# A change to a kernel

A Trainium2 kernel in raw Bass. Each change is traced through the code before it is run; then its result is given, and at the end why.

## The inputs

The reference program's inputs, by name, type and shape:

~~~text
L0_attn_x: float32 [1, 2048, 512]
L0_attn_Wq: float32 [512, 512]
L0_attn_Wk: float32 [128, 512]
L0_attn_Wv: float32 [128, 512]
L0_attn_Wo: float32 [512, 512]
L0_ffn_router_w: float32 [512, 64]
L0_ffn_router_bias: float32 [64]
L0_ffn_wg: float32 [64, 512, 128]
L0_ffn_wu: float32 [64, 512, 128]
L0_ffn_wd: float32 [64, 128, 512]
L0_ffn_swg: float32 [2, 512, 512]
L0_ffn_swu: float32 [2, 512, 512]
L0_ffn_swd: float32 [2, 512, 512]
L0_c: float32 [1, 512]
L0_wmod: float32 [512, 3072]
~~~

## The kernel

This version passes the check below. Parts that the changes do not touch are left out, as marked.

~~~python
from contextlib import ExitStack
import concourse.bass as bass
# ... lines 3 to 8 stand in the diff
ACT = mybir.ActivationFunctionType
AX = mybir.AxisListType
P = 128
T, C = 2048, 512
NT = T // P
KC = C // P
HS, NH, NKV = 32, 16, 4
# ... lines 16 to 18 left out
E, F, TOPK = 64, 128, 4
SH, HC = 2, 4
MAXT = 128
# ... lines 22 to 25 left out
GROUPS = 4
GT = T // GROUPS
# ... lines 28 to 30 left out
class Chain:
    def __init__(self, eng, sem, base=0):
        self.eng, self.sem, self.base, self.n = eng, sem, base, 0
    def step(self, ins):
        ins.then_inc(self.sem, 1)
        self.n += 1
    def last(self):
        self.eng.wait_ge(self.sem, self.base + self.n)
def wait(eng, sem, value):
    if not (isinstance(value, int) and value <= 0):
        eng.wait_ge(sem, value)
# ... lines 42 to 61 left out
def build_kernel(nc, x, Wq, Wk, Wv, Wo, router_w, router_bias, wg, wu, wd, swg, swu, swd, cvec, wmod, out):
    stack = ExitStack()
    with stack:
        def sb(name, shape, dt=F32, ctx=stack):
            return ctx.enter_context(nc.sbuf_tensor(name, shape, dt))
        def ps(name, shape, dt=F32, ctx=stack):
            return ctx.enter_context(nc.psum_tensor(name, shape, dt))
        def sem(name):
            return stack.enter_context(nc.semaphore(name))
        x_t = x.rearrange("b (t p) c -> p (b t) c", p=P)
        out_t = out.rearrange("b (t p) c -> p (b t) c", p=P)
# ... lines 73 to 85 stand in the diff
        tile_expert = nc.dram_tensor("tile_expert", [1, P], I32, kind="Internal").ap()
        eid_row = sb("eid_row", [1, P], I32)
        end_row = sb("end_row", [1, E], I32)
        pairs = sb("pairs", [1, 1], I32)
        s_tile_expert = sem("s_tile_expert")
        s_held = {name: sem("s_held_" + name) for name in ("DVE", "Pool", "SP", "Activation")}
        s_ident = sem("s_ident")
        s_in = [sem(f"s_in{i}") for i in range(10)]
        s_stacked = [sem(f"s_stacked{i}") for i in range(GROUPS)]
# ... lines 95 to 100 stand in the diff
            K4 = A("K4", [P, NKV, T], BF16)
            rw = A("rw", [P, KC, E])
            rbias = A("rbias", [P, E])
            QT = A("QT", [P, GROUPS, 2, NKV, GT], BF16)
            KT = A("KT", [P, GROUPS, 2, GT], BF16)
            with ExitStack() as pro:
                prologue(nc, pro, sb, ps, sem, locals())
            with ExitStack() as mid:
                attention(nc, mid, sb, ps, sem, locals())
        with ExitStack() as tail:
            shared_experts(nc, tail, sb, ps, sem, locals())
        with ExitStack() as tail:
            routed_experts(nc, tail, sb, ps, sem, locals())
        with ExitStack() as tail:
            finish(nc, tail, sb, sem, locals())
def prologue(nc, ctx, sb, ps, sem, g):
    X, V, Q4, K4, WoT = (g[k] for k in ("X", "V", "Q4", "K4", "WoT"))
    QT, KT = g["QT"], g["KT"]
    ident, ones = g["ident"], g["ones"]
    s_in = g["s_in"]
    B = lambda name, shape, dt=F32: sb(name, shape, dt, ctx)
# ... lines 122 to 133 left out
    room = Q4[:].rearrange("p h t -> p (h t)").bitcast(F32)
    wm = room[:, 0:6 * KC * C].rearrange("p (r k s n) -> p r k s n", r=3, k=KC, s=2)
    Wqo = room[:, 6 * KC * C:8 * KC * C].rearrange("p (s o c) -> p s o c", s=2, o=KC)
    room = K4[:].rearrange("p h t -> p (h t)").bitcast(F32)
# ... lines 138 to 140 left out
    s_c, s_sc, s_scb, s_mod, s_modc, s_wt, s_wtc, s_dve, s_xh, s_tr, s_hT, s_q, s_k, s_v, s_hi, s_lo, s_vc, s_ln = (
        sem("p_" + n) for n in ("c", "sc", "scb", "mod", "modc", "wt", "wtc", "dve", "xh", "tr", "hT", "q", "k", "v",
                                "hi", "lo", "vc", "ln"))
    s_wm = [sem(f"p_wm{i}") for i in range(3)]
# ... lines 145 to 165 left out
    with nc.Block() as block:
        @block.sync
        def _(sp):
# ... lines 169 to 174 left out
            for i in range(4):
                sp.dma_start(X[:, XQ * i:XQ * (i + 1)], g["x_t"][:, XQ * i:XQ * (i + 1)]).then_inc(s_in[3 + i], 16)
# ... lines 177 to 182 left out
            sp.dma_start(g["rbias"][:], g["router_bias"].rearrange("(a e) -> a e", a=1).broadcast_to([P, E])).then_inc(s_in[9], 16)
# ... lines 184 to 191 left out
        def _(pool):
# ... lines 193 to 195 left out
            pool.affine_select(out=ident[:], in_=ident[:], compare_op=ALU.not_equal, fill=1.0, base=0,
                               pattern=[[-1, P]], channel_multiplier=1).then_inc(g["s_ident"], 1)
        @block.scalar
        def _(act):
            act.wait_ge(s_c, 16)
            act.activation(sc[:], cT[:], ACT.Silu).then_inc(s_sc, 1)
            for n in range(TURNS):
                act.wait_ge(s_wt, n + 1)
                if n < KC:
                    dst = WqT[:, n]
                elif n < KC + 2:
                    dst = WkvT[:, n - KC].rearrange("p k o -> p (k o)")
                else:
                    dst = WoT[:, n - KC - 2]
# ... lines 210 to 233 left out
        def _(dve):
# ... lines 235 to 281 left out
            dve.tensor_copy(g["sb_row"][:], psV[1][:]).then_inc(s_modc, 1)
            dve.wait_ge(s_mod, 5)
            dve.tensor_scalar(g["cb1_row"][:], psK[0][:], 1.0, None, ALU.add).then_inc(s_modc, 1)
# ... lines 285 to 358 left out
def stack_group(sp, g, q):
    tok = slice(q * T // GROUPS, (q + 1) * T // GROUPS)
    for j in range(HPG):
        for r in range(4):
            rows, dst = slice(j * HS, (j + 1) * HS), slice(r * HS, (r + 1) * HS)
            sp.dma_start(g["Q4"][dst, j::HPG, tok], g["QT"][rows, q, r // 2]).then_inc(g["s_stacked"][q], 16)
            sp.dma_start(g["K4"][dst, j, tok], g["KT"][rows, q, r % 2]).then_inc(g["s_stacked"][q], 16)
def attention(nc, ctx, sb, ps, sem, g):
    X, V, Q4, K4, WoT = (g[k] for k in ("X", "V", "Q4", "K4", "WoT"))
    ident, LG = g["ident"], g["LG"]
    B = lambda name, shape, dt=F32: sb(name, shape, dt, ctx)
# ... lines 370 to 373 left out
    room = g["QT"][:].rearrange("p q r h n -> p (q r h n)").bitcast(F32)
    S = B("S", [P, 8, SW])
    den = B("den", [P, 8])
    nm = B("nm", [P, 8])
    PT = room[:, 0:2 * HPG * KW].rearrange("p (s j n) -> p s j n", s=2, j=HPG)
    yT, t1, xh, h2, h2t = (room[:, 2 * HPG * KW + i * C:2 * HPG * KW + (i + 1) * C] for i in range(5))
    yT, h2t = yT.rearrange("p (u n) -> p u n", u=NKV), h2t.rearrange("p (k n) -> p k n", k=KC)
    skP = B("skP", [P, 2, HPG * SINK])
    skT = B("skT", [HPG * SINK, P])
    Vs = B("Vs", [HPG * SINK, NKV, P])
# ... lines 384 to 390 stand in the diff
    rstd = B("rstd2", [P, 1])
    rt = B("rt2", [P, 2])
    v8 = B("v8", [P, 8])
    i8 = B("i8", [P, 8], U32)
    lgb = B("lgb", [P, E])
    psS = [ps(f"psS{i}", [P, C], F32, ctx) for i in range(2)]
    psT = [ps(f"psTa{i}", [P, C], F32, ctx) for i in range(2)]
    psO = ps("psO", [P, C], F32, ctx)
    psA = ps("psA", [P, C], F32, ctx)
    psX = ps("psX", [P, C], F32, ctx)
    psL = ps("psL", [P, E], F32, ctx)
    (s_mask, s_vs, s_vcur, s_scores, s_masked, s_exp, s_turned, s_copied_a, s_copied_d, s_sinkw, s_sinkt, s_sinkc,
     s_rb, s_pv, s_yu, s_y, s_part, s_proj, s_res, s_x1, s_st, s_xh, s_scaled, s_h2, s_h2w, s_h2t, s_h2c, s_h2tw,
     s_logit, s_lgread, s_top) = (sem("a_" + n) for n in (
# ... lines 405 to 427 left out
    with nc.Block() as block:
        @block.sync
        def _(sp):
            stack_group(sp, g, GROUPS - 1)
            sp.wait_ge(s_vs, 1)
            for j in range(HPG):
                sp.dma_start(Vs[j * SINK:(j + 1) * SINK, :, j * HS:(j + 1) * HS],
                             V[0:SINK, 0, :].rearrange("p (g d) -> p g d", g=NKV)).then_inc(s_vs, 16)
# ... lines 436 to 444 stand in the diff
            pool.memset(Vs[:], 0.0).then_inc(s_vs, 1)
            pool.memset(mask[:], 0.0).then_inc(s_mask, 1)
            pool.wait_ge(s_mask, 1)
            def keep(m, lo, n, base, step, mult):
                pool.affine_select(out=mask[:, m, lo:lo + n], in_=mask[:, m, lo:lo + n], compare_op=ALU.is_ge,
                                   fill=-NEG, base=base, pattern=[[step, n]], channel_multiplier=mult).then_inc(s_mask, 1)
# ... lines 451 to 458 left out
            def slot(qt, n):
                j, u = n % HPG, n // HPG
                if n == 2 and tile_in(qt, 0):
# ... lines 462 to 464 left out
                    pool.tensor_copy(Vc[:, 0:w], V[:, bass.ds(qt - (w - 1), w)]).then_inc(s_vcur, 1)
# ... lines 466 to 473 left out
                if n == 8 and tile_in(qt, 1):
                    Xr = X[:, bass.ds(qt - 1, 1)].rearrange("p a c -> p (a c)")
                    wait(pool, s_res, qt)
                    pool.tensor_tensor(Xr, Xr, t1[:], ALU.add).then_inc(s_x1, 1)
                if n == 15 and tile_in(qt, 1):
                    wait(pool, s_xh, qt)
                    pool.tensor_tensor(xh[:], xh[:], g["cb1_row"][:], ALU.mult).then_inc(s_scaled, 1)
# ... lines 481 to 483 left out
                    pool.tensor_tensor(h2[:], xh[:], g["sb_row"][:], ALU.add).then_inc(s_h2, 1)
# ... lines 485 to 604 left out
        def _(dve):
            def masked(qt, n):
# ... lines 607 to 614 left out
                dve.tensor_tensor_reduce(S[:, n % 8, 0:w], psS[n % 2][:, 0:w], mask[:, m, 0:w], 1.0, 3e38,
                                         ALU.add, ALU.min, nm[:, n % 8:n % 8 + 1]).then_inc(s_masked, 1)
# ... lines 617 to 621 left out
            STEPS = 14
            def step(ins):
                ins.then_inc(s_st, 1)
            def since(qt, k):
                wait(dve, s_st, (qt - 1) * STEPS + k)
            def norm_steps(qt, n):
# ... lines 628 to 650 left out
                if n == 14:
                    since(qt, 14)
                    wait(dve, s_h2, qt - 1)
                    dve.tensor_scalar(xh[:], X[:, bass.ds(qt - 1, 1)].rearrange("p a c -> p (a c)"), mv[:, 0:1], y,
                                      ALU.subtract, ALU.mult).then_inc(s_xh, 1)
            def top_steps(qt, n):
# ... lines 657 to 662 left out
                if n == 10:
                    wait(dve, s_lgread, qt - 1)
                    dve.tensor_tensor(lgb[:], lg, g["rbias"][:], ALU.add).then_inc(s_top, 1)
# ... lines 666 to 675 left out
                    dve.tensor_copy(g["EIDX"][:, bass.ds(qt - 2, 1)].rearrange("p a c -> p (a c)"), i8[:])
            def slot(qt, n):
# ... lines 678 to 681 left out
                if j == 0 and tile_in(qt, back):
# ... lines 683 to 686 left out
                    dve.reciprocal(rden[:, v % 2], den[:, b:b + HPG]).then_inc(s_rden, 1)
# ... lines 688 to 691 left out
                if j == 0 and tile_in(qt, back):
                    wait(dve, s_rden, G + 1)
                    dve.tensor_copy(RB[:, v % 2], rden[:, v % 2].unsqueeze(2).broadcast_to([P, HPG, HS])).then_inc(s_rb, 1)
# ... lines 695 to 699 left out
                if j == 3 and tile_in(qt, back):
# ... lines 701 to 703 left out
                    dve.tensor_tensor(yT[:, v, :], yU[:, v % 2, :], psO[:, P:2 * P], ALU.mult).then_inc(s_y, 1)
                if n == 6 and tile_in(qt, 1):
                    wait(dve, s_part, qt * U)
                    wait(dve, s_x1, qt - 1)
                    dve.tensor_tensor(t1[:], psA[:], g["ga_row"][:], ALU.mult).then_inc(s_res, 1)
                if tile_in(qt, 1):
                    norm_steps(qt, n)
                if tile_in(qt, 2):
                    top_steps(qt, n)
            dve.wait_ge(s_mask, 8)
            dve.wait_ge(g["s_in"][9], 16)
            for n in range(M_AHEAD):
# ... lines 716 to 747 stand in the diff
    cnt_i = B("cnt_i", [P, E], I32)
    tiles = B("tiles", [P, E])
# ... lines 750 to 759 stand in the diff
    posf = B("posf", [P, NT, TOPK])
    eid_f = B("eid_f", [P, 1])
    eid_i = B("eid_i", [P, 1], I32)
# ... lines 763 to 815 stand in the diff
                    pe.wait_ge(s_cnt, 1)
                    pe.wait_ge(s_bef, 2)
                    pe.matmul(psR[0][:, 0:E], g["ones"][:], MP[:, NT, :], start=True, stop=True).then_inc(s_rank, 1)
                if m == RANK_AT:
                    for h in (1, 0):
                        if h == 0:
                            pe.wait_ge(s_seen, 1)
                        t = slice(h * NT // 2, (h + 1) * NT // 2)
# ... lines 824 to 831 stand in the diff
                    for k in range(TOPK):
                        for half in range(2):
                            ins = pe.matmul(psR[1][:, 0:P], place[:, t % 2, k], token[:, t % 2, half, k],
# ... lines 835 to 882 stand in the diff
                if m < 2:
                    for k in (2 * m, 2 * m + 1):
                        ch.step(dve.tensor_tensor(OH[:, :, k, :], iota_e[:, 0:E].unsqueeze(1).broadcast_to([P, NT, E]),
                                                  EIDX[:, :, k:k + 1].broadcast_to([P, NT, E]), ALU.is_equal))
                if m == 2:
                    ch.last()
                    ch.step(dve.tensor_tensor(M[:], OH[:, :, 0, :], OH[:, :, 1, :], ALU.add))
                    for k in range(2, TOPK):
                        ch.last()
                        ch.step(dve.tensor_tensor(M[:], M[:], OH[:, :, k, :], ALU.add))
                if m == 3:
                    for t in range(NT):
                        ch.last()
                        ins = dve.tensor_tensor(MP[:, t + 1, :], MP[:, t, :], M[:, t, :], ALU.add)
# ... lines 897 to 908 stand in the diff
                    ch.last()
                    dve.tensor_tensor(lk[:], lk[:], mxk[:].unsqueeze(2).broadcast_to([P, NT, TOPK]), ALU.subtract).then_inc(s_lk, 1)
                if m == 9:
                    dve.wait_ge(s_ek, 1)
                    ch.step(dve.tensor_reduce(sumk[:], lk[:], AX.X, ALU.add))
                    ch.last()
                    ch.step(dve.reciprocal(sumk[:], sumk[:]))
                    ch.last()
                    ch.step(dve.tensor_tensor(GATE[:], lk[:], sumk[:].unsqueeze(2).broadcast_to([P, NT, TOPK]), ALU.mult))
                if m == 8:
                    dve.wait_ge(s_rank, 1)
                    dve.tensor_scalar(cnt_i[:], psR[0][:, 0:E], 1.0, float(P - 1), ALU.max, ALU.add).then_inc(s_seen, 1)
# ... lines 921 to 933 left out
                if m == 10:
# ... lines 935 to 938 left out
                    ch.last()
                    dve.tensor_scalar(eid_i[:], eid_f[:], float(E - 1), None, ALU.min).then_inc(s_eid, 1)
                if m == 11:
                    dve.wait_ge(s_rank, 3)
                    for h in range(2):
                        t = slice(h * NT // 2, (h + 1) * NT // 2)
                        ins = dve.tensor_tensor(R[:, t, :], psR[h][:].rearrange("p (t e) -> p t e", e=E),
                                                base[:].unsqueeze(1).broadcast_to([P, NT // 2, E]), ALU.add)
                        if h == 0:
# ... lines 948 to 960 stand in the diff
                    ch.last()
                    ch.step(dve.tensor_scalar(slot_i[:, 0], POSI[:], 7, None, ALU.arith_shift_right))
# ... lines 963 to 974 stand in the diff
                    if t >= 2:
                        dve.wait_ge(s_table, t - 1)
                    columns = iota_e[:].unsqueeze(1).broadcast_to([P, TOPK, P])
                    dve.tensor_tensor(place[:, t % 2], columns,
                                      slot_f[:, 1, t, :].unsqueeze(2).broadcast_to([P, TOPK, P]), ALU.is_equal)
                    ch.step(dve.tensor_tensor(where[:, t % 2], columns,
                                              slot_f[:, 0, t, :].unsqueeze(2).broadcast_to([P, TOPK, P]), ALU.is_equal))
# ... lines 982 to 1021 stand in the diff
    DEEP = 4
    ident = g["ident"]
    W = B("W", [P, RING, 2, KC, F])
    WD = B("rWD", [P, RING, C])
    XT = B("rX", [P, DEEP, C + E])
    weight = B("weight", [P, 2])
    xT = B("rxT", [P, 2, KC, P])
    sg = B("rsg", [P, 2, F])
    hid = B("rhid", [P, 2, F])
# ... lines 1031 to 1035 left out
    psY = [ps(f"rpY{i}", [P, C], F32, ctx) for i in range(2)]
    s_w = [sem(f"r_w{i}") for i in range(RING)]
    s_x = [sem(f"r_x{i}") for i in range(DEEP)]
# ... lines 1039 to 1041 left out
    s_added = [sem(f"r_added{i}") for i in range(2)]
    s_ends, s_tok, s_to, s_weight = (sem("r_" + n) for n in ("ends", "tok", "to", "weight"))
    s_wready, s_tr, s_xt, s_gu, s_silu, s_h, s_ht, s_hc, s_down, s_y = (
        sem("r_" + n) for n in ("wready", "tr", "xt", "gu", "silu", "h", "ht", "hc", "down", "y"))
    wg_v = g["wg"].rearrange("e (p k) f -> e p (k f)", k=KC)
    wu_v = g["wu"].rearrange("e (p k) f -> e p (k f)", k=KC)
# ... lines 1048 to 1068 left out
    with nc.Block() as block:
        @block.sync
        def _(sp):
            def load(i, b):
                e = i * RING + b
                if not (isinstance(i, int) and i == 0):
                    sp.wait_ge(s_down, sp.value_load(ends[0:1, b:b + 1], min_val=1, max_val=MAXT))
                one = bass.ds(e, 1)
                sp.dma_start(W[:, b, 0].rearrange("p k f -> p (k f)"), wg_v[one].rearrange("a p n -> (a p) n")).then_inc(s_w[b], 16)
                sp.dma_start(W[:, b, 1].rearrange("p k f -> p (k f)"), wu_v[one].rearrange("a p n -> (a p) n")).then_inc(s_w[b], 16)
                sp.dma_start(WD[:, b], g["wd"][one].rearrange("a p n -> (a p) n")).then_inc(s_w[b], 16)
            def landed(i, b):
                sp.wait_ge(s_w[b], 48 * (i + 1))
# ... lines 1082 to 1087 left out
            with sp.Fori(1, E // RING) as i:
                sp.dma_start(ends[:], g["end_row"][0:1, bass.ds((i - 1) * RING, RING)]).then_inc(s_ends, 16)
# ... lines 1090 to 1100 left out
        def _(pool):
            def gather(t, r):
# ... lines 1103 to 1105 left out
                pool.tensor_copy(tok[:, r:r + 1], g["TOKI"][:, bass.ds(t, 1)]).then_inc(s_tok, 1)
                pool.wait_ge(s_tok, t + 1)
                hold(pool, g)
                pool.indirect_dma_start(out=XT[:, r], out_offset=None, in_=g["h2_rows"].rearrange("t p c -> (t p) c"),
                                        in_offset=bass.IndirectOffsetOnAxis(ap=tok[:, r:r + 1], axis=0)).then_inc(s_x[r], 16)
            def scatter(h, r):
# ... lines 1112 to 1115 left out
                pool.tensor_copy(to[:, b:b + 1], g["TOKI"][:, bass.ds(t, 1)]).then_inc(s_to, 1)
# ... lines 1117 to 1119 left out
                pool.indirect_dma_start(out=g["total"][b].rearrange("t p c -> (t p) c"),
                                        out_offset=bass.IndirectOffsetOnAxis(ap=to[:, b:b + 1], axis=0),
                                        in_=Y[:, r], in_offset=None, compute_op=ALU.add).then_inc(s_added[b], 16)
            def step(h, r):
                t = h * 2 + r % 2
                if not (isinstance(h, int) and t < 3):
                    scatter(h - 2 + r % 2, (r + 1) % DEEP)
                gather(t + DEEP, r)
# ... lines 1128 to 1140 left out
        def _(pe):
# ... lines 1142 to 1160 left out
            def hidden(t, b):
                pe.wait_ge(s_h, t + 1)
                wait(pe, s_hc, t)
                pe.transpose(psH[:], hid[:, b], ident[:]).then_inc(s_ht, 1)
            def down(t, b, e):
                pe.wait_ge(s_hc, t + 1)
                wait(pe, s_y, t - 1)
                pe.matmul(psY[b][:], hT[:, b], WD[:, bass.ds(e % RING, 1)].rearrange("p a n -> p (a n)"),
                          start=True, stop=True).then_inc(s_down, 1)
            def step(h, r):
                b = r % 2
                t = h * 2 + b
                if b == 0:
                    e1 = None if isinstance(h, int) and t == 0 else expert(t - 1)
                    e2 = None if isinstance(h, int) and t == 0 else expert(t - 2)
                else:
                    e1, e2 = experts["next"], experts["last"]
                rows(t, r)
                if e2 is not None:
                    hidden(t - 2, b)
                if e1 is not None:
                    gate_up(t - 1, 1 - b, e1)
                if b == 0:
                    experts["next"], experts["last"] = expert(t), e1
                if e2 is not None:
                    down(t - 2, b, e2)
# ... lines 1187 to 1196 left out
        def _(act):
            def rows(t, b):
                act.wait_ge(s_tr, t + 1)
                wait(act, s_gu, t - 1)
                act.activation(xT[:, b].rearrange("p k n -> p (k n)"), psX[b][:], ACT.Copy).then_inc(s_xt, 1)
            def silu(t, b):
                act.wait_ge(s_gu, t + 1)
                wait(act, s_h, t - 1)
                act.activation(sg[:, b], psGU[b][:, 0, :], ACT.Silu).then_inc(s_silu, 1)
            def step(h, r):
                b = r % 2
                t = h * 2 + b
                rows(t, b)
                if not (isinstance(h, int) and t == 0):
                    silu(t - 1, 1 - b)
# ... lines 1212 to 1215 left out
        def _(dve):
            def weights(t, r):
# ... lines 1218 to 1221 left out
                dve.tensor_copy(weight[:, b:b + 1], XT[:, r, bass.ds(C + e, 1)]).then_inc(s_weight, 1)
            def mult(t, b):
                dve.wait_ge(s_silu, t + 1)
                wait(dve, s_ht, t - 1)
                dve.wait_ge(s_weight, t + 1)
                dve.scalar_tensor_tensor(out=hid[:, b], in0=sg[:, b], scalar=weight[:, b:b + 1], in1=psGU[b][:, 1, :],
                                         op0=ALU.mult, op1=ALU.mult).then_inc(s_h, 1)
            def hidden(t, b):
                dve.wait_ge(s_ht, t + 1)
                wait(dve, s_down, t - 1)
                dve.tensor_copy(hT[:, b], psH[:]).then_inc(s_hc, 1)
            def output(h, r):
                b = r % 2
                dve.wait_ge(s_down, h * 2 + b + 1)
                wait(dve, s_added[b], 16 * (h - 1))
                dve.tensor_tensor(Y[:, r], psY[b][:], g["gb_row"][:], ALU.mult).then_inc(s_y, 1)
            def step(h, r):
                b = r % 2
                t = h * 2 + b
                weights(t, r)
                if not (isinstance(h, int) and h == 0):
                    hidden(t - 2, b)
                if not (isinstance(h, int) and t == 0):
                    mult(t - 1, 1 - b)
                if not (isinstance(h, int) and h == 0):
                    output(h - 1, (r + 2) % DEEP)
            def drain(pairs, r):
                T2 = pairs * 2
                hidden(T2 - 2, 0)
                mult(T2 - 1, 1)
                output(pairs - 1, (r + 2) % DEEP)
                hidden(T2 - 1, 1)
                output(pairs - 1, (r + 3) % DEEP)
            sweep(dve, step, drain)
# ... lines 1256 to 1262 stand in the diff
    with nc.Block() as block:
        def totals(eng, parts):
            for i in parts:
                t = slice(i * n, (i + 1) * n)
                for dst, src in ((X, g["total"][0]), (T1, g["total"][1])):
                    eng.dma_start(dst[:, t], src[t].rearrange("t p c -> p t c")).then_inc(s_totals[i], 16)
        @block.sync
# ... lines 1270 to 1272 left out
        def _(dve):
            for i in range(PARTS):
                t = slice(i * n, (i + 1) * n)
                dve.wait_ge(s_totals[i], 32)
                dve.tensor_tensor(X[:, t], X[:, t], T1[:, t], ALU.add).then_inc(s_sum, 1)
        @block.scalar
        def _(act):
            for i in range(PARTS):
                t = slice(i * n, (i + 1) * n)
                act.wait_ge(s_sum, i + 1)
                act.dma_start(g["out_t"][:, t], X[:, t]).then_inc(s_out, 16)
            act.wait_ge(s_out, 16 * PARTS)
# ... lines 1285 to 1305 left out
~~~

## The check

Each version is built for the chip and then run in the instruction-level simulator with its race detector on. The run must end, and the outputs must be finite and agree with the reference within bounds. A version can fail by a data race, a semaphore race, a deadlock, NaN or inf, wrong values, a read of memory that it has not written, or a refusal by the build. The simulator fills memory that was never written with NaN and refuses most reads of bytes that still belong to an earlier tile. The race detector takes semaphore waits and drains, with what follows from them, as order. Queue order serves between TensorE's matmuls and transposes, except in the row-tile case below; on another engine it does not order a compute instruction's write after an earlier compute instruction's read, whatever the distance. It also counts as data races, when nothing orders them, two engines on one PSUM bank and 32-partition quadrant, reads included; two matmuls from different row tiles of one tiling mode into one bank and quadrant; and two Pool instructions in which different Q7 cores both read or both write the same 16 partitions, the cores being counted from each operand's start partition. A wait on an engine's compute instruction covers its earlier compute instructions. Most reads of SBUF or PSUM bytes last written under another tensor's name are refused, padding included.

## Change 1, to the kernel above

~~~diff
--- before.py
+++ after.py
@@ -3,6 +3,7 @@
 from concourse import mybir
 F32 = mybir.dt.float32
 BF16 = mybir.dt.bfloat16
+F32R = mybir.dt.float32r
 I32 = mybir.dt.int32
 U32 = mybir.dt.uint32
 ALU = mybir.AluOpType
@@ -73,13 +74,9 @@
         h2_rows = nc.dram_tensor("h2_rows", [NT + 1, P, C + E], F32, kind="Internal").ap()
         h2t_cols = nc.dram_tensor("h2t_cols", [NT, P, KC, P], F32, kind="Internal").ap()
         total = [nc.dram_tensor(f"total{i}", [NT + 1, P, C], F32, kind="Internal").ap() for i in range(2)]
-        X = sb("X", [P, NT, C])
         ident = sb("ident", [P, P])
         ones = sb("ones", [P, P])
-        ga_row = sb("ga_row", [P, C])
         gb_row = sb("gb_row", [P, C])
-        cb1_row = sb("cb1_row", [P, C])
-        sb_row = sb("sb_row", [P, C])
         LG = sb("LG", [P, NT, E])
         EIDX = sb("EIDX", [P, NT, 8])
         TOKI = sb("TOKI", [P, MAXT + AHEAD_TILES], I32)
@@ -95,6 +92,10 @@
         attn = ExitStack()
         with attn:
             A = lambda name, shape, dt=F32: sb(name, shape, dt, attn)
+            X = A("X", [P, NT, C])
+            ga_row = A("ga_row", [P, C])
+            cb1_row = A("cb1_row", [P, C])
+            sb_row = A("sb_row", [P, C])
             WoT = A("WoT", [P, KC, C])
             V = A("V", [P, NT, P])
             Q4 = A("Q4", [P, NH, T], BF16)
@@ -384,7 +385,7 @@
     Vc = B("Vc", [P, WT, P])
     RB = B("RB", [P, 2, HPG, HS])
     rden = B("rden", [P, 2, HPG])
-    s_rden = sem("a_rden")
+    s_rden, s_xw = sem("a_rden"), sem("a_xw")
     yU = B("yU", [P, 2, P])
     stats = B("stats2", [P, 6])
     mv = B("mv2", [P, 2])
@@ -436,9 +437,12 @@
             with sp.Fori(0, NT) as i:
                 sp.wait_ge(s_h2, i + 1)
                 sp.dma_start(g["h2_rows"][bass.ds(i, 1), :, 0:C].rearrange("a p c -> (a p) c"), h2[:]).then_inc(s_h2w, 16)
+                sp.dma_start(g["total"][0][bass.ds(i, 1)].rearrange("a p c -> (a p) c"),
+                             X[:, bass.ds(i, 1)].rearrange("p a c -> p (a c)")).then_inc(s_xw, 16)
                 sp.wait_ge(s_h2c, i + 1)
                 sp.dma_start(g["h2t_cols"][bass.ds(i, 1)].rearrange("a p k n -> p (a k) n"), h2t[:]).then_inc(s_h2tw, 16)
             sp.wait_ge(s_h2w, 16 * NT)
+            sp.wait_ge(s_xw, 16 * NT)
             sp.wait_ge(s_h2tw, 16 * NT)
         @block.gpsimd
         def _(pool):
@@ -716,32 +720,42 @@
                 masked(0, n)
             sweep(dve, slot)
 def shared_experts(nc, ctx, sb, ps, sem, g):
-    X, LG, EIDX = (g[k] for k in ("X", "LG", "EIDX"))
+    LG, EIDX = g["LG"], g["EIDX"]
     B = lambda name, shape, dt=F32: sb(name, shape, dt, ctx)
     GT = 4
     NG = NT // GT
     NCH = SH * HC
     STEPS = NG * NCH
-    WG = B("WG", [P, SH, KC, HC * P])
-    WU = B("WU", [P, SH, KC, HC * P])
-    WD = B("WD", [P, SH, HC, C])
-    HT = B("HT", [P, 2, GT, KC, P])
-    sg = B("sg", [P, 2, C])
-    hid = B("hid", [P, NCH, C])
-    tmp = B("tmp", [P, 2, C])
+    WG = B("WG", [P, 2, SH, KC, HC * P], F32R)
+    WU = B("WU", [P, 2, SH, KC, HC * P], F32R)
+    WD = B("WD", [P, 2, SH, HC, C], F32R)
+    HT = B("HT", [P, 2, GT, KC, P], F32R)
+    hid = B("hid", [P, 2, NCH, C], F32R)
+    HTin = B("HTin", [P, GT, KC, P])
+    work = B("work", [P, 4, C])
+    sg = work[:, 0:2]
+    tmp = work[:, 2:4]
+    PARTS = ((0, 0), (0, 1), (1, 0))
+    room = B("room", [P, 2560])
+    whole = lambda w, part, s: w[:, part, s].rearrange("p k n -> p (k n)")
+    rows_at, room_at = HTin[:].rearrange("p t k n -> p (t k n)"), room[:, 0:HC * C]
+    pieces = [(WG, 0, room_at), (WU, 0, work[:].rearrange("p s n -> p (s n)")), (WG, 1, rows_at),
+              (WU, 1, room_at), (WD, 0, rows_at), (WD, 1, room_at)]
     psG = [ps(f"psG{i}", [P, C], F32, ctx) for i in range(2)]
     psU = [ps(f"psU{i}", [P, C], F32, ctx) for i in range(2)]
     psY = [ps(f"psY{i}", [P, C], F32, ctx) for i in range(2)]
-    s_w = [sem(f"h_w{i}") for i in range(3)]
-    s_ht = [sem(f"h_ht{i}") for i in range(2)]
-    s_gate, s_up, s_silu, s_hid, s_down, s_add, s_t = (sem("h_" + n) for n in ("gate", "up", "silu", "hid", "down", "add", "t"))
-    iota_i = B("iota_i", [P, P], I32)
+    s_w = [sem(f"h_w{i}") for i in range(6)]
+    s_whi, s_wlo_d, s_wlo_p, s_ht, s_hthi, s_htlo, s_hhi, s_hlo = (
+        sem("h_" + n) for n in ("whi", "wlo_d", "wlo_p", "ht", "hthi", "htlo", "hhi", "hlo"))
+    s_stored = [sem(f"h_stored{i}") for i in range(2)]
+    s_gate, s_up, s_silu, s_hid, s_down, s_add = (sem("h_" + n) for n in ("gate", "up", "silu", "hid", "down", "add"))
+    PR = B("PR", [P, NT, E])
+    iota_i = PR[:, 0:P // E].rearrange("p t e -> p (t e)").bitcast(I32)
     iota_e = B("iota_e", [P, P])
     iota_pi = B("iota_pi", [P, 1], I32)
     iota_p = B("iota_p", [P, 1])
     before = B("before", [P, P])
-    OH = B("OH", [P, NT, TOPK, E])
-    PR = B("PR", [P, NT, TOPK, E])
+    OH = B("OH", [P, NT, TOPK, E], BF16)
     M = B("M", [P, NT, E])
     MP = B("MP", [P, NT + 1, E])
     R = B("R", [P, NT, E])
@@ -750,10 +764,10 @@
     incl = B("incl", [P, E])
     base = B("base", [P, E])
     GATE = B("GATE", [P, NT, TOPK])
-    DG = B("DG", [P, NT, E])
+    DG = R
     POSI = B("POSI", [P, NT, TOPK], I32)
-    empty = B("empty", [P, P])
-    zeros = B("zeros", [P, C + E])
+    empty = PR[:, 0:P // E].rearrange("p t e -> p (t e)")
+    zeros = M[:].rearrange("p t e -> p (t e)")[:, 0:C + E]
     lk = B("lk", [P, NT, TOPK])
     mxk = B("mxk", [P, NT])
     sumk = B("sumk", [P, NT])
@@ -763,53 +777,72 @@
     cmp_e = B("cmp_e", [P, E])
     slot_i = B("slot_i", [P, 2, NT, TOPK], I32)
     slot_f = B("slot_f", [P, 2, NT, TOPK])
-    place = B("place", [P, 2, TOPK, P], BF16)
-    where = B("where", [P, 2, TOPK, P])
-    token = B("token", [P, 2, 2, TOPK, P], BF16)
+    place = room[:, 0:512].bitcast(BF16).rearrange("p (b k n) -> p b k n", b=2, k=TOPK)
+    where = room[:, 512:1536].rearrange("p (b k n) -> p b k n", b=2, k=TOPK)
+    token = room[:, 1536:2560].bitcast(BF16).rearrange("p (b s k n) -> p b s k n", b=2, s=2, k=TOPK)
     psR = [ps(f"psR{i}", [P, C], F32, ctx) for i in range(2)]
-    s_zero, s_pad, s_dense, s_dstored, s_total = (sem("d_" + n) for n in ("zero", "pad", "dense", "dstored", "total"))
+    s_zero, s_pad, s_dense, s_dstored = (sem("d_" + n) for n in ("zero", "pad", "dense", "dstored"))
     s_iota, s_bef, s_cnt, s_rank, s_d, s_lk, s_ek, s_eid, s_seen, s_place, s_table, s_toks = (
         sem("d_" + n) for n in ("iota", "bef", "cnt", "rank", "d", "lk", "ek", "eid", "seen", "place", "table", "toks"))
     COUNT_AT, RANK_AT, TABLE_AT = 5, 8, 16
     with nc.Block() as block:
         @block.sync
         def _(sp):
-            sp.dma_start(WG[:], g["swg"].rearrange("s (p k) h -> p s k h", k=KC)).then_inc(s_w[0], 16)
-            sp.dma_start(WU[:], g["swu"].rearrange("s (p k) h -> p s k h", k=KC)).then_inc(s_w[1], 16)
-            for n in range(NG):
-                if n >= 2:
-                    sp.wait_ge(s_up, NCH * (n - 1))
-                for t in range(GT):
-                    sp.dma_start(HT[:, n % 2, t], g["h2t_cols"][n * GT + t]).then_inc(s_ht[n % 2], 16)
-                if n == 0:
-                    sp.dma_start(WD[:], g["swd"].rearrange("s (c p) n -> p s c n", p=P)).then_inc(s_w[2], 16)
+            def rows_in(n):
+                if n:
+                    sp.wait_ge(s_hthi, n)
+                    sp.wait_ge(s_htlo, n)
+                sp.dma_start(HTin[:], g["h2t_cols"][n * GT:(n + 1) * GT].rearrange("t p k n -> p t k n")).then_inc(s_ht, 16)
+            def weights_in(i, src, *split):
+                for sem_, value in split:
+                    sp.wait_ge(sem_, value)
+                sp.dma_start(pieces[i][2].rearrange("p (k n) -> p k n", k=KC), src).then_inc(s_w[i], 16)
+            wg_v = g["swg"].rearrange("s (p k) h -> s p k h", k=KC)
+            wu_v = g["swu"].rearrange("s (p k) h -> s p k h", k=KC)
+            wd_v = g["swd"].rearrange("s (c p) n -> s p c n", p=P)
+            rows_in(0)
+            weights_in(0, wg_v[0])
+            weights_in(1, wu_v[0])
+            weights_in(2, wg_v[1], (s_hthi, 1), (s_htlo, 1))
+            weights_in(3, wu_v[1], (s_whi, 1), (s_wlo_d, 1))
+            weights_in(4, wd_v[0], (s_whi, 3), (s_wlo_d, 2))
+            weights_in(5, wd_v[1], (s_whi, 4), (s_wlo_p, 2))
+            sp.wait_ge(s_whi, 5)
+            sp.wait_ge(s_wlo_p, 3)
+            rows_in(1)
             sp.wait_ge(s_eid, 1)
             sp.dma_start(g["tile_expert"].rearrange("a p -> p a"), eid_i[:]).then_inc(g["s_tile_expert"], 16)
             sp.wait_ge(g["s_tile_expert"], 16)
             sp.dma_start(g["eid_row"][:], g["tile_expert"]).then_inc(g["s_tile_expert"], 16)
             sp.wait_ge(g["s_tile_expert"], 32)
+            rows_in(2)
             sp.wait_ge(s_dense, 1)
             sp.dma_start(g["h2_rows"][0:NT, :, C:].rearrange("t p e -> p t e"), DG[:]).then_inc(s_dstored, 16)
             sp.wait_ge(s_zero, 1)
-            sp.dma_start(g["h2_rows"][NT], zeros[:]).then_inc(s_pad, 16)
+            sp.dma_start(g["h2_rows"][NT], zeros).then_inc(s_pad, 16)
             sp.dma_start(g["total"][0][NT], zeros[:, 0:C]).then_inc(s_pad, 16)
-            for t in range(NT + 1):
-                sp.dma_start(g["total"][1][t], zeros[:, 0:C]).then_inc(s_pad, 16)
-            sp.wait_ge(s_pad, 16 * (NT + 3))
+            sp.dma_start(g["total"][1][NT], zeros[:, 0:C]).then_inc(s_pad, 16)
+            sp.wait_ge(s_pad, 16 * 3)
             sp.wait_ge(s_dstored, 16)
+            for n in range(3, NG):
+                rows_in(n)
         @block.tensor
         def _(pe):
-            pe.wait_ge(s_w[0], 16)
-            pe.wait_ge(s_w[1], 16)
             def up(n, c):
                 i = n * NCH + c
-                for w, bank, done in ((WG, psG, s_gate), (WU, psU, s_up)):
+                s = c // HC
+                for w, bank, done, split in ((WG, psG, s_gate, s_wlo_d), (WU, psU, s_up, s_wlo_p)):
                     if i >= 2:
                         pe.wait_ge(s_hid, i - 1)
+                    if n == 0 and c % HC == 0:
+                        pe.wait_ge(s_whi, 2 * s + (1 if w is WG else 2))
+                        pe.wait_ge(split, s + 1)
                     for k in range(KC):
-                        ins = pe.matmul(bank[i % 2][:].rearrange("p (t n) -> p t n", t=GT),
-                                        w[:, c // HC, k, (c % HC) * P:(c % HC + 1) * P],
-                                        HT[:, n % 2, :, k, :], start=(k == 0), stop=(k == KC - 1))
+                        for a, b in PARTS:
+                            ins = pe.matmul(bank[i % 2][:].rearrange("p (t n) -> p t n", t=GT),
+                                            w[:, a, s, k, (c % HC) * P:(c % HC + 1) * P],
+                                            HT[:, b, :, k, :], start=(k == 0 and a + b == 0),
+                                            stop=(k == KC - 1 and a == 1))
                     ins.then_inc(done, 1)
             def dispatch_step(m):
                 if m == COUNT_AT:
@@ -824,8 +857,8 @@
                         bank = psR[h][:].rearrange("p (t e) -> p t e", e=E)
                         pe.matmul(bank, before[:], M[:, t, :], start=True, stop=False)
                         pe.matmul(bank, g["ones"][:], MP[:, t, :], start=False, stop=True).then_inc(s_rank, 1)
-                if m > TABLE_AT:
-                    t = m - TABLE_AT - 1
+                if m > TABLE_AT + 1:
+                    t = m - TABLE_AT - 2
                     if t == 0:
                         pe.wait_ge(s_seen, 2)
                     pe.wait_ge(s_place, t + 1)
@@ -835,48 +868,82 @@
                                             start=(t + k + half == 0), stop=(t == NT - 1 and k == TOPK - 1 and half == 1))
                     ins.then_inc(s_table, 1)
             for n in range(NG):
-                pe.wait_ge(s_ht[n % 2], 16 * GT * (n // 2 + 1))
+                pe.wait_ge(s_hthi, n + 1)
+                pe.wait_ge(s_htlo, n + 1)
                 for c in range(NCH):
                     up(n, c)
                     dispatch_step(n * NCH + c)
                 if n == NG - 1:
                     dispatch_step(STEPS)
                 if n == 0:
-                    pe.wait_ge(s_w[2], 16)
-                pe.wait_ge(s_hid, NCH * (n + 1))
+                    pe.wait_ge(s_whi, 6)
+                    pe.wait_ge(s_wlo_p, 4)
+                pe.wait_ge(s_hlo, NCH * (n + 1))
                 for t in range(GT):
                     i = n * GT + t
                     if i >= 2:
                         pe.wait_ge(s_add, i - 1)
                     for c in range(NCH):
-                        ins = pe.matmul(psY[i % 2][:], hid[:, c, t * P:(t + 1) * P], WD[:, c // HC, c % HC, :],
-                                        start=(c == 0), stop=(c == NCH - 1))
+                        for a, b in PARTS:
+                            ins = pe.matmul(psY[i % 2][:], hid[:, a, c, t * P:(t + 1) * P], WD[:, b, c // HC, c % HC, :],
+                                            start=(c + a + b == 0), stop=(c == NCH - 1 and a == 1))
                     ins.then_inc(s_down, 1)
+                    if i == NT - GT:
+                        dispatch_step(STEPS + 1)
         @block.scalar
         def _(act):
+            def high_rows(n):
+                act.wait_ge(s_ht, 16 * (n + 1))
+                if n:
+                    act.wait_ge(s_up, NCH * n)
+                act.activation(HT[:, 0].rearrange("p t k n -> p (t k n)"), HTin[:].rearrange("p t k n -> p (t k n)"),
+                               ACT.Copy).then_inc(s_hthi, 1)
+            def high_weights(i):
+                w, s, src = pieces[i]
+                act.wait_ge(s_w[i], 16)
+                act.activation(whole(w, 0, s), src, ACT.Copy).then_inc(s_whi, 1)
             def store(t):
-                act.wait_ge(s_t, t + 1)
-                act.dma_start(g["total"][0][t], X[:, t]).then_inc(s_total, 16)
-            for i in range(STEPS):
-                act.wait_ge(s_gate, i + 1)
-                if i >= 2:
-                    act.wait_ge(s_hid, i - 1)
-                act.activation(sg[:, i % 2], psG[i % 2][:], ACT.Silu).then_inc(s_silu, 1)
-                if i == RANK_AT:
-                    act.wait_ge(s_lk, 1)
-                    act.activation(lk[:], lk[:], ACT.Exp).then_inc(s_ek, 1)
-                if i >= NCH and i % NCH >= NCH - GT:
-                    store((i // NCH - 1) * GT + i % NCH - (NCH - GT))
-            for t in range(NT - GT, NT):
-                store(t)
-            act.wait_ge(s_total, 16 * NT)
+                act.wait_ge(s_add, t + 1)
+                act.dma_start(g["total"][1][t], tmp[:, t % 2]).then_inc(s_stored[t % 2], 16)
+            high_rows(0)
+            for i in range(2):
+                high_weights(i)
+            for n in range(NG):
+                for c in range(NCH):
+                    i = n * NCH + c
+                    act.wait_ge(s_gate, i + 1)
+                    if i >= 2:
+                        act.wait_ge(s_hlo, i - 1)
+                    if i == 0:
+                        act.wait_ge(s_wlo_p, 1)
+                    act.activation(sg[:, i % 2], psG[i % 2][:], ACT.Silu).then_inc(s_silu, 1)
+                    act.wait_ge(s_hid, i + 1)
+                    if n and c == 0:
+                        act.wait_ge(s_down, GT * n)
+                    act.activation(hid[:, 0, c], sg[:, i % 2], ACT.Copy).then_inc(s_hhi, 1)
+                    if n == 0 and c < 4:
+                        high_weights(2 + c)
+                    if i == RANK_AT:
+                        act.wait_ge(s_lk, 1)
+                        act.activation(lk[:], lk[:], ACT.Exp).then_inc(s_ek, 1)
+                if n < NG - 1:
+                    high_rows(n + 1)
+                for t in range(n * GT, (n + 1) * GT):
+                    store(t)
+            for b in range(2):
+                act.wait_ge(s_stored[b], 16 * NT // 2)
         @block.vector
         def _(dve):
             ch = Chain(dve, s_d)
+            def chosen(dst, k, src):
+                ch.last()
+                ch.step(dve.tensor_tensor(PR[:], OH[:, :, k, :], src[:], ALU.mult))
+                ch.last()
+                ch.step(dve.tensor_reduce(dst[:, :, k:k + 1].rearrange("p t a -> p (t a)"), PR[:], AX.X, ALU.add))
             def dispatch_step(m):
                 if m == 0:
                     dve.wait_ge(s_iota, 2)
-                    ch.step(dve.tensor_copy(iota_e[:], iota_i[:]))
+                    ch.step(dve.tensor_copy(iota_e[:], iota_i))
                     ch.step(dve.tensor_copy(iota_p[:], iota_pi[:]))
                     ch.step(dve.memset(MP[:, 0, :], 0.0))
                     ch.last()
@@ -897,12 +964,9 @@
                         if t < NT - 1:
                             ch.step(ins)
                     ins.then_inc(s_cnt, 1)
-                if 4 <= m < 6:
-                    for k in (2 * (m - 4), 2 * (m - 4) + 1):
-                        ch.step(dve.tensor_tensor(PR[:, :, k, :], OH[:, :, k, :], LG[:], ALU.mult))
-                if m == 6:
-                    ch.last()
-                    ch.step(dve.tensor_reduce(lk[:], PR[:], AX.X, ALU.add))
+                if 4 <= m < 7:
+                    for k in {4: (0,), 5: (1,), 6: (2, 3)}[m]:
+                        chosen(lk, k, LG)
                 if m == 7:
                     ch.last()
                     ch.step(dve.tensor_reduce(mxk[:], lk[:], AX.X, ALU.max))
@@ -948,13 +1012,9 @@
                             ch.step(ins)
                     ins.then_inc(s_seen, 1)
                     dve.wait_ge(s_seen, 2)
-                if 12 <= m < 14:
-                    ch.last()
-                    for k in (2 * (m - 12), 2 * (m - 12) + 1):
-                        ch.step(dve.tensor_tensor(PR[:, :, k, :], OH[:, :, k, :], R[:], ALU.mult))
-                if m == 14:
-                    ch.last()
-                    ch.step(dve.tensor_reduce(posf[:], PR[:], AX.X, ALU.add))
+                if 12 <= m < 15:
+                    for k in {12: (0,), 13: (1,), 14: (2, 3)}[m]:
+                        chosen(posf, k, R)
                 if m == 15:
                     ch.last()
                     ch.step(dve.tensor_copy(POSI[:], posf[:]))
@@ -963,12 +1023,19 @@
                     ch.step(dve.tensor_scalar(slot_i[:, 1], POSI[:], P - 1, None, ALU.bitwise_and))
                     ch.last()
                     ch.step(dve.tensor_copy(slot_f[:], slot_i[:]))
-                if m == TABLE_AT:
-                    for k in range(TOPK):
-                        ch.step(dve.tensor_tensor(PR[:, :, k, :], OH[:, :, k, :],
-                                                  GATE[:, :, k:k + 1].broadcast_to([P, NT, E]), ALU.mult))
-                if m == TABLE_AT + 1:
-                    dve.tensor_reduce(DG[:], PR[:].rearrange("p t k e -> p t e k"), AX.X, ALU.add).then_inc(s_dense, 1)
+                if m in (TABLE_AT, TABLE_AT + 1):
+                    for k in range(2 * (m - TABLE_AT), 2 * (m - TABLE_AT) + 2):
+                        ch.last()
+                        ins = dve.tensor_tensor(DG[:] if k == 0 else PR[:], OH[:, :, k, :],
+                                                GATE[:, :, k:k + 1].broadcast_to([P, NT, E]), ALU.mult)
+                        ch.step(ins)
+                        if k:
+                            ch.last()
+                            ins = dve.tensor_tensor(DG[:], DG[:], PR[:], ALU.add)
+                            if k < TOPK - 1:
+                                ch.step(ins)
+                            else:
+                                ins.then_inc(s_dense, 1)
                 if m >= TABLE_AT:
                     t = m - TABLE_AT
                     ch.last()
@@ -982,40 +1049,63 @@
                     ch.last()
                     ch.step(dve.tensor_scalar(token[:, t % 2, 0], where[:, t % 2], iota_p[:], None, ALU.mult))
                     dve.tensor_scalar(token[:, t % 2, 1], where[:, t % 2], float(t * P - T), None, ALU.mult).then_inc(s_place, 1)
+            def token_table():
+                dve.memset(g["TOKI"][:, MAXT:], 0).then_inc(s_toks, 1)
+                dve.wait_ge(s_table, NT)
+                ch.step(dve.tensor_scalar(empty, psR[1][:, 0:P], 0.0, iota_p[:], ALU.is_equal, ALU.mult))
+                ch.last()
+                dve.scalar_tensor_tensor(out=g["TOKI"][:, 0:MAXT], in0=psR[1][:, 0:P], scalar=float(T), in1=empty,
+                                         op0=ALU.add, op1=ALU.add).then_inc(s_toks, 1)
+            def low_rows(n):
+                dve.wait_ge(s_hthi, n + 1)
+                dve.tensor_tensor(HT[:, 1], HTin[:], HT[:, 0].bitcast(F32), ALU.subtract).then_inc(s_htlo, 1)
+            def low_hidden(c, i):
+                dve.wait_ge(s_hhi, i + 1)
+                dve.tensor_tensor(hid[:, 1, c], sg[:, i % 2], hid[:, 0, c].bitcast(F32), ALU.subtract).then_inc(s_hlo, 1)
+            def low_weights(i):
+                w, s, src = pieces[i]
+                dve.wait_ge(s_whi, i + 1)
+                dve.tensor_tensor(whole(w, 1, s), src, whole(w, 0, s).bitcast(F32), ALU.subtract).then_inc(s_wlo_d, 1)
+            low_rows(0)
+            low_weights(0)
             for n in range(NG):
-                if n:
-                    dve.wait_ge(s_down, GT * n)
                 for c in range(NCH):
                     i = n * NCH + c
                     dve.wait_ge(s_silu, i + 1)
                     dve.wait_ge(s_up, i + 1)
-                    dve.tensor_tensor(hid[:, c], sg[:, i % 2], psU[i % 2][:], ALU.mult).then_inc(s_hid, 1)
-                    dispatch_step(i)
-                if n == NG - 1:
-                    dve.memset(g["TOKI"][:, MAXT:], 0).then_inc(s_toks, 1)
-                    dve.wait_ge(s_table, NT)
-                    ch.step(dve.tensor_scalar(empty[:], psR[1][:, 0:P], 0.0, iota_p[:], ALU.is_equal, ALU.mult))
-                    ch.last()
-                    dve.scalar_tensor_tensor(out=g["TOKI"][:, 0:MAXT], in0=psR[1][:, 0:P], scalar=float(T), in1=empty[:],
-                                             op0=ALU.add, op1=ALU.add).then_inc(s_toks, 1)
+                    dve.tensor_tensor(sg[:, i % 2], sg[:, i % 2], psU[i % 2][:], ALU.mult).then_inc(s_hid, 1)
+                    if c == NCH - 1:
+                        low_hidden(c, i)
+                        if n < NG - 1:
+                            low_rows(n + 1)
+                        dispatch_step(i)
+                    else:
+                        dispatch_step(i)
+                        low_hidden(c, i)
+                    if i == 0:
+                        low_weights(2)
                 for t in range(GT):
                     i = n * GT + t
+                    if i == NT - GT + 1:
+                        token_table()
                     dve.wait_ge(s_down, i + 1)
                     if i >= 2:
-                        dve.wait_ge(s_t, i - 1)
+                        dve.wait_ge(s_stored[i % 2], 16 * (i // 2))
                     dve.tensor_tensor(tmp[:, i % 2], psY[i % 2][:], g["gb_row"][:], ALU.mult).then_inc(s_add, 1)
         @block.gpsimd
         def _(pool):
-            pool.memset(zeros[:], 0.0).then_inc(s_zero, 1)
-            pool.iota(iota_i[:], pattern=[[1, P]], base=0, channel_multiplier=0).then_inc(s_iota, 1)
+            pool.iota(iota_i, pattern=[[1, P]], base=0, channel_multiplier=0).then_inc(s_iota, 1)
             pool.iota(iota_pi[:], pattern=[[0, 1]], base=0, channel_multiplier=1).then_inc(s_iota, 1)
             pool.memset(before[:], 1.0).then_inc(s_bef, 1)
             pool.wait_ge(s_bef, 1)
             pool.affine_select(out=before[:], in_=before[:], compare_op=ALU.is_ge, fill=0.0, base=-1,
                                pattern=[[1, P]], channel_multiplier=-1).then_inc(s_bef, 1)
-            for i in range(NT):
-                pool.wait_ge(s_add, i + 1)
-                pool.tensor_tensor(X[:, i], X[:, i], tmp[:, i % 2], ALU.add).then_inc(s_t, 1)
+            for i in (1, 3, 4, 5):
+                w, s, src = pieces[i]
+                pool.wait_ge(s_whi, i + 1)
+                pool.tensor_tensor(whole(w, 1, s), src, whole(w, 0, s).bitcast(F32), ALU.subtract).then_inc(s_wlo_p, 1)
+            pool.wait_ge(s_rank, 3)
+            pool.memset(zeros, 0.0).then_inc(s_zero, 1)
 def routed_experts(nc, ctx, sb, ps, sem, g):
     B = lambda name, shape, dt=F32: sb(name, shape, dt, ctx)
     RING = 8
@@ -1256,7 +1346,7 @@
 def finish(nc, ctx, sb, sem, g):
     PARTS = 8
     n = NT // PARTS
-    X = g["X"]
+    X = sb("sum", [P, NT, C], F32, ctx)
     T1 = sb("T1", [P, NT, C], F32, ctx)
     s_totals = [sem(f"f_totals{i}") for i in range(PARTS)]
     s_sum, s_out = sem("f_sum"), sem("f_out")
~~~

### Trace

1. Hunks in order.
   - F32R alias is added.
   - X, ga_row, cb1_row and sb_row move from the outer stack into `attn`.
   - s_xw is new; SP stores X tiles into `total[0]` during attention.
   - Shared experts: WG, WU, WD, HT, hid become F32R with a high/low axis; HTin, work and room stage data; new semaphores.
   - Aliases: iota_i and empty in PR, zeros in M, DG = R, place/where/token in room. OH is BF16.
   - SP, PE, ACT, DVE and Pool streams are rewritten; the table lags one more step.
   - `finish` allocates its own "sum".

2. X lifetime. Who reads X after `attn` closes? shared_experts takes only LG and EIDX, and finish binds `X = sb("sum", ...)` and fills it by DMA. gb_row stays outer. `locals()` is evaluated at the prologue call, after the A(...) lines.

3. The X store. SP waits `s_h2 >= i+1`; Pool's h2 add for tile i follows, on Pool, its `tensor_tensor(Xr, Xr, t1...)`, since DVE's xh of that tile is needed between. A wait on that Pool instruction covers the earlier write. X[:, i] is not written later in the printed lines. `sp.wait_ge(s_xw, 16 * NT)` = 256 is the total of all 16 stores, so sharing the semaphore does no harm.

4. Space, in bytes per partition. Outer: 512+512+2048+4096+512, TOKI about 544 (AHEAD_TILES is left out), 512+256+32, about 9024. Shared: WG, WU, WD 98304; HT 16384; hid 32768; HTin 8192; work 8192; room 10240: 174080. PR 4096, iota_e 512, two columns 64, before 512, OH 8192, M 4096, MP 4352, R 4096: 200000. cnt_i, tiles, incl, base 1024; GATE, POSI 512; lk, mxk, sumk, posf 640; eid 64; cmp_e 256; slots 1024: 203520. The sum is about 212544. The Trainium skill's SBUF page gives about 208 KiB usable, 212992. It fits by about 450 bytes unless AHEAD_TILES exceeds roughly 120. PSUM stays at 8 banks.

5. Weight staging. Piece 0 goes to room, 1 to work, 2 to HTin after s_hthi 1 and s_htlo 1. Piece 3 into room waits s_whi 1 and s_wlo_d 1: both readers of piece 0. Piece 4 into HTin waits s_whi 3 and s_wlo_d 2: both readers of piece 2 (DVE does 0 then 2). Piece 5 into room waits s_whi 4 and s_wlo_p 2: both readers of piece 3 (Pool does 1, 3, 4, 5). rows_in(1) waits s_whi 5 and s_wlo_p 3, piece 4's readers. Every overwrite is covered.

6. Could staging deadlock? ACT converts 0 and 1 first, then 2 to 5 after steps 0 to 3. PE at c=0 needs whi 1/wlo_d 1 and whi 2/wlo_p 1; at c=4 it needs whi 3/wlo_d 2 and whi 4/wlo_p 2. ACT's piece 4 at c=2 needs wlo_d 2, which DVE gives at the end of step 0 after whi 3. Before the down matmuls, whi 6 and wlo_p 4. Each producer lies earlier than its consumer.

7. work holds piece 1 and then sg. ACT itself read it in high_weights(1), and queue order would not protect that read from the Silu write. `if i == 0: act.wait_ge(s_wlo_p, 1)` follows Pool's wait on s_whi 2, so both readers are finished. tmp, written much later, inherits that order.

8. The sg cycle at i=2: Silu waits s_hlo 1, whose low_hidden(0) waited s_hhi 1, itself after the DVE multiply. All readers of slot 0 are done. PE rewrites psG[0] after s_hid 1, and that multiply had waited on s_silu 1. At n=1, c=0, ACT waits s_down 4 before hid; DVE's low half follows through s_hhi.

9. HT is now single. high_rows(n+1) waits s_up 8(n+1), the last reading matmul; low_rows(n+1) waits s_hthi n+2. HTin's reload waits for both halves. For n=0 to 1, SP's rows_in(1) depends only on early weights. rows_in(2) follows s_eid (step 10), needed at step 15. rows_in(3) follows s_dense (step 17) and s_zero, needed at step 23. No cycle shows.

10. DVE at step 7 calls low_rows(1) before dispatch 7, which gives s_lk. ACT finishes high_rows(1) before waiting s_lk at step 8, so the order is consistent. At step 8 PE waits s_seen 1 from DVE dispatch 8, whose inputs PE has already produced.

11. Aliases. iota_i is read at m=0 and `ch.last()` ends that step; PR is next written at m=4. zeros waits `s_rank >= 3`, after the matmuls reading M; DVE's M reads precede s_cnt, which PE had waited on. DG overwrites R at m=16 after ch.last, with posf finished at m=14. The last DG add is outside the chain, yet many later chained steps are waited on before empty writes PR. All views keep the owning tensor's name.

12. Does place overwrite live staging data in room? DVE first writes it at step 16, after s_up 17, and PE had passed whi 6 and wlo_p 4 in n=0. Sizes: 512 floats make 1024 BF16, 1024 floats, 1024 floats make 2048 BF16; all match.

13. Table lag. PE handles t = m-18, for m=18..31, then 32 and 33, so t=0..15. DVE at step t+16 waits s_table t-1, that is PE's t-2 at that same step, which needs an older s_place. The call at i == 12 gives s_table 16, and token_table runs at i=13 after DVE's add 12. PE's wait s_add 11 is met earlier.

14. Output stores. DVE's tmp at i=2 waits s_stored[0] 16; ACT stores t=0 after s_add 1. Slot semaphores hold one DMA at a time; finals are 128 each. total[1] rows 0..15 come from these, row 16 from zeros; s_pad 48 is three DMAs.

15. Operands. Both matmul sides are F32R written as F32R, and low parts subtract a bitcast F32 of the rounded value. Starts occur once per group (`k == 0 and a + b == 0`, `c + a + b == 0`) and stops at a == 1. Three products drop only low times low, so values should remain close to float32. Pool touches SBUF only. The Trainium skill does not say how F32R rounds.

16. No fault was found. The riskiest new access is Silu's write over staged piece 1, closed by `act.wait_ge(s_wlo_p, 1)`; the remaining doubts are the narrow space margin and F32R handling. The forecast is a pass.

Verdict before the run: it passes the check (chance of passing: 77 in 100).

### Result

The version passed the check.

## Why change 1 passed

A near version was refused by the build:

~~~text
AssertionError: ran out of SBUF while allocating tensor zeros (dt.float32[128, 576]); need 2304B, have 1248B (base=228096, top=229344)
  line 112, in build_kernel: shared_experts(nc, tail, sb, ps, sem, locals())
  line 768, in shared_experts: zeros = B("zeros", [P, C + E])
  line 724, in <lambda>: B = lambda name, shape, dt=F32: sb(name, shape, dt, ctx)
  line 67, in sb: return ctx.enter_context(nc.sbuf_tensor(name, shape, dt))
~~~

From that version to this one (the hunks that bear on the fault; 10 others are left out):

~~~diff
--- before.py
+++ after.py
@@ -733,20 +733,23 @@
     hid = B("hid", [P, 2, NCH, C], F32R)
     HTin = B("HTin", [P, GT, KC, P])
-    sg = B("sg", [P, 2, C])
-    tmp = B("tmp", [P, 2, C])
+    work = B("work", [P, 4, C])
+    sg = work[:, 0:2]
+    tmp = work[:, 2:4]
     PARTS = ((0, 0), (0, 1), (1, 0))
-    staged = hid[:].rearrange("p s c n -> p (s c n)").bitcast(F32).rearrange("p (i n) -> p i n", i=4)
     room = B("room", [P, 2560])
     whole = lambda w, part, s: w[:, part, s].rearrange("p k n -> p (k n)")
-    pieces = [(WG, 0, staged[:, 0]), (WU, 0, staged[:, 1]), (WG, 1, staged[:, 2]), (WU, 1, staged[:, 3]),
-              (WD, 0, room[:, 0:HC * C]), (WD, 1, room[:, 0:HC * C])]
+    rows_at, room_at = HTin[:].rearrange("p t k n -> p (t k n)"), room[:, 0:HC * C]
+    pieces = [(WG, 0, room_at), (WU, 0, work[:].rearrange("p s n -> p (s n)")), (WG, 1, rows_at),
+              (WU, 1, room_at), (WD, 0, rows_at), (WD, 1, room_at)]
     psG = [ps(f"psG{i}", [P, C], F32, ctx) for i in range(2)]
     psU = [ps(f"psU{i}", [P, C], F32, ctx) for i in range(2)]
     psY = [ps(f"psY{i}", [P, C], F32, ctx) for i in range(2)]
     s_w = [sem(f"h_w{i}") for i in range(6)]
-    s_whi, s_wlo_d, s_wlo_p, s_ht, s_hthi, s_htlo, s_hhi, s_hlo, s_stored = (
-        sem("h_" + n) for n in ("whi", "wlo_d", "wlo_p", "ht", "hthi", "htlo", "hhi", "hlo", "stored"))
+    s_whi, s_wlo_d, s_wlo_p, s_ht, s_hthi, s_htlo, s_hhi, s_hlo = (
+        sem("h_" + n) for n in ("whi", "wlo_d", "wlo_p", "ht", "hthi", "htlo", "hhi", "hlo"))
+    s_stored = [sem(f"h_stored{i}") for i in range(2)]
     s_gate, s_up, s_silu, s_hid, s_down, s_add = (sem("h_" + n) for n in ("gate", "up", "silu", "hid", "down", "add"))
-    iota_i = B("iota_i", [P, P], I32)
+    PR = B("PR", [P, NT, E])
+    iota_i = PR[:, 0:P // E].rearrange("p t e -> p (t e)").bitcast(I32)
     iota_e = B("iota_e", [P, P])
     iota_pi = B("iota_pi", [P, 1], I32)
@@ -754,5 +757,4 @@
     before = B("before", [P, P])
     OH = B("OH", [P, NT, TOPK, E], BF16)
-    PR = B("PR", [P, NT, E])
     M = B("M", [P, NT, E])
     MP = B("MP", [P, NT + 1, E])
@@ -765,6 +767,6 @@
     DG = R
     POSI = B("POSI", [P, NT, TOPK], I32)
-    empty = B("empty", [P, P])
-    zeros = B("zeros", [P, C + E])
+    empty = PR[:, 0:P // E].rearrange("p t e -> p (t e)")
+    zeros = M[:].rearrange("p t e -> p (t e)")[:, 0:C + E]
     lk = B("lk", [P, NT, TOPK])
     mxk = B("mxk", [P, NT])
@@ -1067,21 +1083,17 @@
                         dispatch_step(i)
                         low_hidden(c, i)
-                if n == NG - 1:
-                    dve.memset(g["TOKI"][:, MAXT:], 0).then_inc(s_toks, 1)
-                    dve.wait_ge(s_table, NT)
-                    ch.step(dve.tensor_scalar(empty[:], psR[1][:, 0:P], 0.0, iota_p[:], ALU.is_equal, ALU.mult))
-                    ch.last()
-                    dve.scalar_tensor_tensor(out=g["TOKI"][:, 0:MAXT], in0=psR[1][:, 0:P], scalar=float(T), in1=empty[:],
-                                             op0=ALU.add, op1=ALU.add).then_inc(s_toks, 1)
+                    if i == 0:
+                        low_weights(2)
                 for t in range(GT):
                     i = n * GT + t
+                    if i == NT - GT + 1:
+                        token_table()
                     dve.wait_ge(s_down, i + 1)
                     if i >= 2:
-                        dve.wait_ge(s_stored, 16 * (i - 1))
+                        dve.wait_ge(s_stored[i % 2], 16 * (i // 2))
                     dve.tensor_tensor(tmp[:, i % 2], psY[i % 2][:], g["gb_row"][:], ALU.mult).then_inc(s_add, 1)
         @block.gpsimd
         def _(pool):
-            pool.memset(zeros[:], 0.0).then_inc(s_zero, 1)
-            pool.iota(iota_i[:], pattern=[[1, P]], base=0, channel_multiplier=0).then_inc(s_iota, 1)
+            pool.iota(iota_i, pattern=[[1, P]], base=0, channel_multiplier=0).then_inc(s_iota, 1)
             pool.iota(iota_pi[:], pattern=[[0, 1]], base=0, channel_multiplier=1).then_inc(s_iota, 1)
             pool.memset(before[:], 1.0).then_inc(s_bef, 1)
@@ -1093,4 +1105,6 @@
                 pool.wait_ge(s_whi, i + 1)
                 pool.tensor_tensor(whole(w, 1, s), src, whole(w, 0, s).bitcast(F32), ALU.subtract).then_inc(s_wlo_p, 1)
+            pool.wait_ge(s_rank, 3)
+            pool.memset(zeros, 0.0).then_inc(s_zero, 1)
 def routed_experts(nc, ctx, sb, ps, sem, g):
     B = lambda name, shape, dt=F32: sb(name, shape, dt, ctx)
~~~

The tightest place was SBUF space. The near version's message rules: at `zeros` it stood at base=228096 with top=229344, 1248 B free against 2304 B needed. `lk`, `mxk`, `sumk`, `posf`, the two eid columns, `cmp_e`, `slot_i` and `slot_f` still followed, about 1984 B with 32-byte rounding, so it was about 3040 B short in all.

The lines that differ free 3328 B: `iota_i` (512) and `empty` (512) become views of `PR`, and `zeros` (2304) becomes a view of `M`. That leaves about 288 B. `work` holds the same 8192 B as the former `sg` and `tmp`, so it saves nothing.

The views need order, which the code supplies. `iota_i` is read at m == 0, closed by `ch.last()`, before PR is first written at m == 4. `empty` is written only in `token_table()`, after PR's last use. The memset of `zeros` moves from Pool's start to behind `pool.wait_ge(s_rank, 3)`, the third rank increment, which follows the last matmul reading M. Left at Pool's start, it would have been overwritten by M's sums (not run).

On a chip. No chip run of this version is shown, and a pass in the simulator leaves that open.

The trace in hindsight. The forecast was right. Step 4 decided it, with step 11 closing the views.

Step 4 is false in its margin: "It fits by about 450 bytes". From the near version's base the end is 228096 - 1024 + 1984 = 229056 against top 229344, about 288 B. Its limit "212992" takes no account of the 32 B by which top 229344 lies below 229376. Its threshold "exceeds roughly 120" rests on the same limit; on the step's own sums those 32 B alone lower it to about 112. The step rested on a guess for `TOKI`, since `AHEAD_TILES` is left out; the result settles that.

The other steps hold. The pass also settles, for the simulator, step 15's open doubt about F32R rounding and operands.

To carry over. When a change splits weights into high and low copies that nearly fill SBUF, add up every buffer to the builder's own top. For each view that saves space, find the wait between the last reader under one name, owner or view, and the first write under the other.
